# A change to a kernel

A Trainium2 kernel in raw Bass. Each change is traced through the code before it is run; then its result is given, and at the end why.

## The inputs

The reference program's inputs, by name, type and shape:

~~~text
L0_attn_x: float32 [1, 2048, 128]
L0_attn_w_qkv: float32 [128, 16, 192]
L0_attn_w_out: float32 [16, 64, 128]
L0_ffn_Wr: float32 [8, 128]
L0_ffn_br: float32 [8]
L0_ffn_W1: float32 [8, 512, 128]
L0_ffn_b1: float32 [8, 512]
L0_ffn_W2: float32 [8, 128, 512]
L0_ffn_b2: float32 [8, 128]
L0_c: float32 [1, 128]
L0_wmod: float32 [128, 768]
~~~

## The kernel

This version passes the check below. Parts that the changes do not touch are left out, as marked.

~~~python
from collections import deque, namedtuple
from contextlib import ExitStack
import concourse.bass as bass
from concourse import mybir
ALU = mybir.AluOpType
ACT = mybir.ActivationFunctionType
AX = mybir.AxisListType
F32 = mybir.dt.float32
F32R = mybir.dt.float32r
I32 = mybir.dt.int32
P = 128
BANK = 512
RING = 4
TURN_BANKS = 3
QG = 256
PAIRS = 8
GROUPS = 8
CHUNKS = 4
PT_SLOTS = 12
PV_BATCH = 11
SCORE_LEAD = 1.4
SCORE_TILES = 20.0
TAKE_ACT = -400.0
TAKE_DVE = 0.0
ADD_DVE = 0.0
PROJ_LEAD = 1
NE = 8
SMALLS_AT = 60000.0
W_LAND = 9500.0
BLANK_ROWS = 7
LN_EPS = 1e-5
MASKED = -2.38e38
LOWEST = -3.4e38
MOD_MIN = 0.25
HOP = 60.0
DRAIN = 180.0
DOUBLING = 2400.0
PUT = 3600.0
GET = 4800.0
PUTS = 4
SQUARE = 32
NEVER = 1e18
Step = namedtuple("Step", "kind key bank use")
def tiles_of(g):
    return 2 * g + 2
def chunks(g):
    return (tiles_of(g) + 3) // 4
def piece(g, r, c):
    tiles = 2 * g + r // 2 + 1
    starts = list(range(0, tiles, BANK // P)) + [tiles]
    if tiles > 1 and tiles % (BANK // P) == 1:
        starts[-2] -= 1
    return starts[c] * P, (starts[c + 1] - starts[c]) * P
def parts_of(p):
    return [(0, 4), (4, 4), (8, 4), (12, 4)] if p < PAIRS - 1 else [(0, 4), (4, 4), (8, 4), (12, 2), (14, 2)]
def groups_of(p, i):
    first, n = parts_of(p)[i]
    return range(first // 2, (first + n) // 2)
def group_before(p, g, n=1):
    i = p * GROUPS + g - n
    return (i // GROUPS, i % GROUPS) if i >= 0 else None
class Plan:
    IN_RING = ("score", "out", "proj", "back", "small", "turn2", "route", "rank", "total", "wturn")
    EMPTIES = {"top": "score", "lo": "proj", "value": "proj", "add": "out", "resid": "back", "smalls": "small",
               "mod2": "turn2", "pick": "route", "slots": "rank", "ends": "total", "wtake": "wturn"}
    def __init__(self):
        groups = [(p, g) for p in range(PAIRS) for g in range(GROUPS)]
        scores = [(p, g, r, c) for p, g in groups for r in range(4) for c in range(chunks(g))]
        turns = [(p, g, j) for p, g in groups for j in range(tiles_of(g))]
        parts = [(p, c) for p in range(PAIRS) for c in range(CHUNKS)]
        splits = [(p, c, j) for p, c in parts for j in range(2)]
        norms = [(p, i) for p in range(PAIRS) for i in range(len(parts_of(p)))]
        ends = [(PAIRS - 1, i) for i in range(len(parts_of(PAIRS - 1)))]
        keys = dict(score=scores, turn=turns, pv=turns, out=norms,
                    proj=[(p, c, j) for p, c in parts for j in range(3)], back=ends,
                    top=scores, exp=[(p, g, r) for p, g in groups for r in range(4)], take=turns,
                    hi=splits, lo=splits, value=parts, sum=groups, norm=norms,
                    add=norms, resid=ends,
                    small=[(0, 0)], smalls=[(0, 0)], fresh=ends, turn2=ends, mod2=ends, route=ends, pick=ends,
# ... lines 80 to 82 left out
        self.number = {key: i for i, key in enumerate(turns)}
        self.total = {kind: len(of) for kind, of in keys.items()}
        self.ahead = {kind: deque(of) for kind, of in keys.items()}
        self.done = {}
        self.uses = {}
        self.emptied = {}
        self.taken = {}
        self.mode = ""
        self.pe, self.act, self.dve = [], [], []
        clock = {"pe": 0.0, "act": 0.0, "dve": 0.0}
        while any(self.ahead.values()):
            engine = min(clock, key=lambda e: clock[e])
            now = clock[engine]
            soon = {kind: self.ready(kind, self.ahead[kind][0]) for kind in self.KINDS[engine] if self.ahead[kind]}
            kind = self.choose_pe(now, soon) if engine == "pe" else self.choose(engine, now, soon)
            if kind is None:
                later = [t for t in soon.values() if now < t < NEVER] + [max(t, now + 5.0) for e, t in clock.items() if e != engine]
                clock[engine] = min(later)
                assert now < 1e8
                continue
            key = self.ahead[kind].popleft()
            clock[engine] = end = now + self.took(kind, key, engine)
            self.finish(kind, key, engine, end)
        self.span = max(clock.values())
        self.sp = self.transfers()
        self.last_score = self.bank_of("score", *scores[-1])
        self.ring_uses = [len(range(b, len(self.uses), RING)) for b in range(RING)]
    BY_PART = ("norm", "add", "resid", "fresh", "mod2", "pick")
    CLOSING = ("out", "back", "turn2", "route", "rank", "total")
    KINDS = dict(pe=("score", "turn", "pv", "out", "proj", "back", "small", "turn2", "route", "rank", "total", "wturn"),
                 act=("hi", "value", "take", "exp", "mod2", "wtake"),
                 dve=("norm", "sum", "lo", "add", "resid", "top", "take", "smalls", "fresh", "pick", "slots", "ends"))
    FIRST = dict(act=("hi", "value"), dve=("sum", "norm", "lo"))
    BIAS = dict(act=dict(take=TAKE_ACT), dve=dict(take=TAKE_DVE, add=ADD_DVE))
    def at(self, kind, *key):
        return self.done.get((kind, key), NEVER)
    def ring_free(self):
        u = len(self.uses)
        return self.emptied.get(u - RING, NEVER) if u >= RING else 0.0
    def ready(self, kind, key):
        at, p, g = self.at, key[0], key[1]
        if kind == "score":
            return max([self.ring_free(), at("lo", p, g // 2, 0)] +
                       [at("lo", p, c, 1) + DOUBLING for c in range(g // 2 + 1)])
        if kind == "turn":
            n = self.number[key]
            free = self.taken.get(n - TURN_BANKS, NEVER) if n >= TURN_BANKS else 0.0
            return max([free] + [at("exp", p, g, r) for r in range(0 if key[2] <= 2 * g else 2, 4)])
        if kind == "pv":
            past = group_before(p, g) if key[2] == 0 and g % 2 == 0 else None
            return max(at("take", *key), at("value", p, key[2] // 4), at("norm", past[0], past[1] // 2) if past else 0.0)
        if kind == "out":
            return max(at("norm", p, g), self.ring_free())
        if kind == "back":
            return max(at("add", p, g), self.ring_free())
        if kind == "proj":
            last = (("score", p - 1, 2 * g + 1, 3, chunks(2 * g + 1) - 1), ("score", p - 1, GROUPS - 1, 3, g),
                    ("pv", p - 1, GROUPS - 1, 4 * g + 3))[key[2]]
            return max(self.ring_free(), at(*last) if p else 0.0)
        if kind == "top":
            past = group_before(p, g, 2)
            k0, w = piece(g, key[2], key[3])
            behind = 0.0
            if past and k0 < tiles_of(past[1]) * P:
                behind = at("turn", past[0], past[1], min((k0 + w) // P, tiles_of(past[1])) - 1)
            return max(at("score", *key), behind)
        if kind == "exp":
            return at("top", p, g, key[2], chunks(g) - 1)
        if kind == "take":
            n = self.number[key]
            return max(at("turn", *key), at("pv", *self.turns[n - PT_SLOTS]) if n >= PT_SLOTS else 0.0)
        if kind == "sum":
            return max(at("exp", p, g, r) for r in range(4))
        if kind == "norm":
            last = groups_of(p, g)[-1]
            i = p * CHUNKS + min(g, CHUNKS - 1) - 2
            return max([self.got(p, last), at("pv", p, last, tiles_of(last) - 1)] +
                       ([at("out", i // CHUNKS, i % CHUNKS)] if i >= 0 else []))
        if kind == "value":
            return at("proj", p, g, 2)
        if kind == "small":
            return max(SMALLS_AT, self.ring_free())
        if kind == "fresh":
            return at("resid", p, g)
        if kind == "total":
            return max(at("pick", p, len(parts_of(p)) - 1), self.ring_free())
        if kind == "wturn":
            free = max(at("pv", p, GROUPS - 1, tiles_of(GROUPS - 1) - 1),
                       at("turn", p, GROUPS - 2, tiles_of(GROUPS - 2) - 1) + W_LAND,
                       at("score", p, GROUPS - 1, 3, chunks(GROUPS - 1) - 1) + W_LAND)
            return max(free, self.ring_free())
        if kind in self.IN_RING:
            return max(at({"turn2": "fresh", "route": "mod2", "rank": "pick"}[kind], *key), self.ring_free())
        return at({"hi": "proj", "lo": "hi", "add": "out", "resid": "back", "smalls": "small", "mod2": "turn2",
                   "pick": "route", "slots": "rank", "ends": "total", "wtake": "wturn"}[kind], *key)
    def get_from(self, p, g):
        before = p * CHUNKS + g // 2 - 2
        free = self.at("norm", before // CHUNKS, before % CHUNKS) if before >= 0 else 0.0
        return max(self.at("sum", p, g) + PUT, free)
    def got(self, p, g):
        return self.get_from(p, g) + GET
    def transfers(self):
        steps = []
        for p in range(PAIRS):
            for g in range(GROUPS):
                steps.append((self.at("sum", p, g), "put", (p, g)))
                steps.append((self.get_from(p, g), "get", (p, g)))
            if p + 1 < PAIRS:
                steps.append((self.at("lo", p, 1, 1) + HOP, "qkv_weights", (p + 1,)))
                steps.append((max(self.at("lo", p, 2, 1), self.at("out", p - 1, CHUNKS - 1) if p else 0.0) + HOP,
                              "out_weights", (p + 1,)))
        rows = (NE - 1) * PAIRS * GROUPS // 4 * P + (PAIRS * 2 + NE - 1) * P
        self.blanks = [(i, min(i + BLANK_ROWS, rows // P)) for i in range(0, rows // P, BLANK_ROWS)]
        quiet = [(p, g) for p in range(PAIRS - 1) for g in range(GROUPS - 4, GROUPS - 1)]
        for (p, g), rows in zip(quiet, self.blanks):
            steps.append((self.get_from(p, g) + HOP, "blank", rows))
        assert len(quiet) >= len(self.blanks)
        order = [Step(kind, key, 0, 0) for _, kind, key in sorted(steps)]
        begun = [0, 0]
        for s in order:
            if s.kind in ("put", "get"):
                begun[s.kind == "get"] += 1
                assert begun[0] - begun[1] <= PUTS
        return order
    def bank_of(self, kind, *key):
        u = self.uses[kind, key]
        return u % RING, u // RING
    def took(self, kind, key, engine):
        whole = kind in ("turn", "pv", "take") and key[2] <= 2 * key[1]
        if engine == "pe":
            columns = self.mode == "pv"
            if kind == "pv":
                return (432.0 if whole else 218.0) + (0.0 if columns else 142.0)
            switch = 97.0 if columns else 0.0
            if kind == "score":
                return 2 * (max(piece(*key[1:])[1], 2 * P) / 2.4 + 18.0) + switch + (0.0 if self.mode == "score" else 50.0)
            if kind == "turn":
                return (436.0 if whole else 218.0) + switch + (56.0 if columns else 0.0)
            if kind == "wturn":
                return (870.0 if key[1] >= NE else 436.0) + switch
            if kind == "proj":
                return 866.0 + switch
            n = 1.0 if kind in ("small", "total") else parts_of(key[0])[key[1]][1] / 4.0
            return n * {"out": 862.0, "back": 436.0, "small": 200.0, "turn2": 436.0, "route": 440.0,
                        "rank": 700.0, "total": 400.0}[kind] + switch
        if kind == "top":
            return piece(*key[1:])[1] / 0.96 + 245.0 + (165.0 if key[3] == chunks(key[1]) - 1 else 0.0)
        if kind == "exp":
            return 0.84 * (2 * key[1] + key[2] // 2 + 1) * P + 477.0
        if kind == "take":
            return 150.0 + (BANK if whole else QG) / (1.2 if engine == "act" else 0.96)
        n = parts_of(key[0])[key[1]][1] / 4.0 if kind in self.BY_PART else 1.0
        return {"hi": 1190.0, "lo": 1384.0, "value": 580.0, "sum": 360.0, "norm": 160.0 + 530.0 * n,
                "add": 160.0 + 590.0 * n, "resid": 500.0 + 1700.0 * n, "smalls": 200.0, "fresh": 2400.0 + 1030.0 * n,
                "mod2": 240.0 + 530.0 * n, "pick": 800.0 + 1000.0 * n, "slots": 1200.0, "ends": 3300.0,
                "wtake": 590.0}[kind]
    def finish(self, kind, key, engine, end):
        bank = use = 0
        if kind in self.IN_RING:
            u = self.uses[kind, key] = len(self.uses)
            bank, use = u % RING, u // RING
        self.done[kind, key] = end + HOP + (DRAIN if engine == "pe" else 0.0)
        if engine == "pe":
            self.mode = kind
        if kind == "take":
            self.taken[self.number[key]] = end + HOP
        if kind in self.EMPTIES:
            filled = key + (2,) if kind == "value" else key
            self.emptied[self.uses[self.EMPTIES[kind], filled]] = end + HOP
        {"pe": self.pe, "act": self.act, "dve": self.dve}[engine].append(Step(kind, key, bank, use))
    def choose(self, engine, now, soon):
        for kind in self.FIRST[engine]:
            if soon.get(kind, NEVER) <= now:
                return kind
        bias = self.BIAS[engine]
        able = [(t + bias.get(kind, 0.0), kind) for kind, t in soon.items() if t <= now]
        return min(able)[1] if able else None
    def tiles_to(self, place):
        if place >= NEVER:
            return NEVER
        p, g = divmod(int(place), GROUPS)
        return p * GROUPS * (GROUPS + 1) + g * (g + 1) + (place - int(place)) * tiles_of(g)
    def choose_pe(self, now, soon):
        def able(kind):
            return soon.get(kind, NEVER) <= now
        def place(kind, steps_in):
            if not self.ahead[kind]:
                return NEVER
            key = self.ahead[kind][0]
            return key[0] * GROUPS + key[1] + steps_in(key)
        score_at = place("score", lambda k: (k[2] * chunks(k[1]) + k[3]) / (4.0 * chunks(k[1])))
        turn_at = place("turn", lambda k: k[2] / float(tiles_of(k[1])))
        waiting = 0
        for key in self.ahead["pv"]:
            if self.at("take", *key) > now:
                break
            waiting += 1
        due = NEVER
        if self.ahead["proj"]:
            p, c, _ = self.ahead["proj"][0]
            due = p * GROUPS + 2 * c - score_at
        early = score_at - turn_at < SCORE_LEAD and self.tiles_to(score_at) - self.tiles_to(turn_at) < SCORE_TILES
        order = [("pv", self.mode == "pv"), ("proj", due <= PROJ_LEAD), ("pv", waiting >= PV_BATCH),
                 ("out", True), ("back", True), ("rank", True), ("turn2", True), ("route", True), ("total", True),
                 ("small", True), ("score", early), ("turn", True), ("score", True), ("pv", True),
                 ("proj", due <= PROJ_LEAD + 2), ("wturn", True)]
        for kind, wanted in order:
            if wanted and able(kind):
                if kind == "wturn" and min(soon.get(k, NEVER) for k in self.CLOSING) < now + 500.0:
                    return None
                return kind
        return None
def adaln_block(nc, x, w_qkv, w_out, Wr, br, W1, b1, W2, b2, c_in, wmod, out):
    _, S, E = x.shape
    _, H, D3 = w_qkv.shape
    D = D3 // 3
    _, FF, _ = W1.shape
    T = S // P
    NC = S // BANK
    TPC = BANK // P
    FT = FF // P
    Q_SCALE = float(D) ** -0.5
    SLOTS = T + NE - 1
    CHOSEN = 4
    MEAN, RSTD, NUMBER, ROW = E, E + 1, E + 2, E + 3
    IN_SLOTS = 12
    NORMED = 4
    EARLY_STARTS = 4
    RSQRT_BITS, NEWTONS = float(0x5f3759df), 3
    B1_AT, B2_AT, W2_AT = FF, FF + FT, FF + FT + E
    EXPERT = W2_AT + FF
    assert E == P and D == 64 and Q_SCALE == 0.125 and FF == BANK
    plan = Plan()
    assert H == 2 * PAIRS and S == GROUPS * QG and NC == CHUNKS and W1.shape[0] == NE
    XROWS = (NE - 1) * S + SLOTS * P
    assert XROWS == P * plan.blanks[-1][1]
    with ExitStack() as ctx:
        def sb(name, shape, dt=F32):
            return ctx.enter_context(nc.sbuf_tensor(name, shape, dt))
        def sem(name):
            return ctx.enter_context(nc.semaphore(name))
# ... lines 324 to 328 left out
        probs = sb("probs", [P, 2, 4, S])
        pT = sb("pT", [P, PT_SLOTS, BANK])
        rinv_b = sb("rinv_b", [P, 2, BANK])
        oT = sb("oT", [P, 2, BANK])
        accT = sb("accT", [P, S])
        row_max = sb("row_max", [P, GROUPS, 4, 4])
# ... lines 335 to 338 left out
        ident = sb("ident", [P, P])
        causal = sb("causal", [P, BANK])
        after = probs[:].rearrange("p a r s -> p (a r s)")
        w2_rows = after[:, 0:NE * FF].rearrange("p (e f) -> p e f", e=NE)
        chosen = after[:, NE * FF:NE * FF + CHOSEN * W2_AT].rearrange("p (s c) -> p s c", s=CHOSEN)
        assert NE * EXPERT >= 4 * S and NE * FF + CHOSEN * W2_AT <= 4 * S
        b1_rows = sb("b1_rows", [NE * FT, P])
        wr_rows = sb("wr_rows", [NE, E])
# ... lines 347 to 372 left out
        earlier = sb("earlier", [P, P])
# ... lines 374 to 387 left out
        def table(n, width):
            first = table_end[0]
            table_end[0] = first + n * width
            return turned_all[:, first:first + n * width].rearrange("p (r c) -> p r c", c=width)
        PAD_E = NE // 2
# ... lines 393 to 404 left out
        spread_rows = nc.dram_tensor("spread_rows", [PAIRS * GROUPS, 4, P], F32).ap()
        x_sorted = nc.dram_tensor("x_sorted", [XROWS, ROW], F32).ap()
        with nc.sbuf_tensor("k_both", [P, NE * EXPERT], F32R) as k_both, \
                nc.sbuf_tensor("q_both", [P, 2, S], F32R) as q_both:
# ... lines 409 to 412 left out
        ps = ctx.enter_context(nc.psum_tensor("ps", [P, 8, BANK], F32))
# ... lines 414 to 417 left out
        ps_two = ps[:, 5:7, :]
        x_in = [sem(f"x_in{c}") for c in range(NC)]
        mod_in = sem("mod_in")
        small_in = sem("small_in")
# ... lines 422 to 441 left out
        hi_ready = sem("hi_ready")
        k_doubled = [sem(f"k_doubled{c}") for c in range(NC)]
        negmax_ready = sem("negmax_ready")
        rinv_set = sem("rinv_set")
# ... lines 446 to 452 left out
        pv_done = sem("pv_done")
        o_ready = sem("o_ready")
        picked = sem("picked")
        run_counted = sem("run_counted")
# ... lines 457 to 488 left out
        def own_half(h):
            return slice(D * h, D * h + D)
        block = ctx.enter_context(nc.Block())
        @block.sync
        def _(sp):
            def load_pair(pair):
                for j in range(3):
                    sp.dma_start(w_pair[:, pair % 2, j, :].rearrange("e (h d) -> e h d", h=2),
                                 w_qkv_pairs[pair, :, :, j * D:(j + 1) * D]).then_inc(w_in[pair % 2], 16)
            def load_out(pair):
                sp.dma_start(wo_pair[:, pair % 2, :], w_out_pairs[pair]).then_inc(wo_in[pair % 2], 16)
            for c in range(NC):
                sp.dma_start(x_sb[:, TPC * c:TPC * c + TPC, 0:E],
                             x_tiles[:, TPC * c:TPC * c + TPC, :]).then_inc(x_in[c], 16)
# ... lines 503 to 512 left out
            for s in plan.sp:
# ... lines 514 to 522 left out
                elif s.kind == "get":
                    g = s.key[1]
                    n, part = p * GROUPS + g, p * NC + g // 2
                    sp.wait_ge(spread_put[n % PUTS], 64 * (n // PUTS) + 64)
                    if part >= 2:
                        sp.wait_ge(o_ready, part - 1)
                    for h in range(2):
                        sp.dma_start(rinv_b[own_half(h), part % 2, QG * (g % 2):QG * (g % 2) + QG
                                            ].rearrange("p (u i) -> p u i", u=2),
                                     spread_rows[n:n + 1, h::2, :].broadcast_to([D, 2, P])
                                     ).then_inc(spread_in[part % 2 if n < PAIRS * GROUPS - 1 else 2], 16)
                elif s.kind == "qkv_weights":
                    if p >= 2:
                        v_bank, v_use = plan.bank_of("proj", p - 2, NC - 1, 2)
                        sp.wait_ge(bank_full[v_bank], v_use + 1)
                    load_pair(p)
                elif s.kind == "out_weights":
                    if p >= 2:
                        o_bank, o_use = plan.bank_of("out", p - 2, NC - 1)
                        sp.wait_ge(bank_full[o_bank], o_use + 1)
                    load_out(p)
# ... lines 544 to 555 left out
            def start_of(k):
                return sp.value_load(tile_start[0:1, k:k + 1], min_val=0, max_val=XROWS - P)
# ... lines 558 to 566 left out
            for k in range(4):
                sp.wait_ge(y_stored[k], 16 * len(range(k, SLOTS, 4)))
        @block.gpsimd
        def _(pool):
# ... lines 571 to 576 left out
            nc.gpsimd.affine_select(out=ident[:], in_=ident[:], compare_op=ALU.not_equal, fill=1.0,
                                    base=0, pattern=[[-1, P]], channel_multiplier=1).then_inc(ident_made, 1)
            nc.gpsimd.affine_select(out=causal[:, BANK - P:], in_=causal[:, BANK - P:], compare_op=ALU.is_ge, fill=MASKED,
                                    base=0, pattern=[[-1, P]], channel_multiplier=1).then_inc(ident_made, 1)
            nc.gpsimd.memset(blank[:, 0:NUMBER], 0.0).then_inc(blank_made, 1)
# ... lines 582 to 594 left out
            for p in range(PAIRS):
                for c in range(NC):
                    k_bank, k_use = plan.bank_of("proj", p, c, 1)
                    pool.wait_ge(bank_free[k_bank], k_use + 1)
                    cols = slice(c * BANK, (c + 1) * BANK)
                    for h in range(2):
                        if h:
# ... lines 602 to 604 left out
                        elif p:
                            pool.wait_ge(k_doubled[NC - 1], 2 * p)
                        nc.gpsimd.tensor_copy(k_split[h][own_half(1 - h), :, cols],
                                              k_split[h][own_half(h), :, cols]).then_inc(k_doubled[c], 1)
            pool.wait_ge(k_doubled[NC - 1], 2 * PAIRS)
            def scatter(i):
                first, n = parts_of(PAIRS - 1)[i]
                pool.wait_ge(slots_ready, i + 1)
                for t in range(first, first + n):
                    pool.indirect_dma_start(x_sorted, bass.IndirectOffsetOnAxis(slot[:, t:t + 1], 0),
                                            x_sb[:, t, :], None).then_inc(scattered, 16)
            pool.wait_ge(blanked, 16 * len(plan.blanks))
            for i in range(len(parts_of(PAIRS - 1)) - 1):
                scatter(i)
            s_bank, s_use = plan.last_score
# ... lines 620 to 637 left out
            nc.gpsimd.iota(tile_starts, pattern=[[P, SLOTS]], base=0, channel_multiplier=0,
                           allow_small_or_imprecise_dtypes=True).then_inc(tables_made, 1)
            scatter(len(parts_of(PAIRS - 1)) - 1)
            for k in range(SLOTS):
                pool.wait_ge(y_taken, k + 1)
                numbers = tile_in[:, k % IN_SLOTS, NUMBER:ROW].bitcast(I32)
                pool.indirect_dma_start(out_rows, bass.IndirectOffsetOnAxis(numbers, 0), tile_y[:, k % 4, :], None,
                                        bounds_check=S - 1, oob_is_err=False).then_inc(y_stored[k % 4], 16)
        @block.tensor
        def _(pe):
# ... lines 648 to 652 left out
            def turn_tokens(base, tiles):
                for c in range(NC):
                    pe.wait_ge(norm_ready, base + c + 1)
                    if c >= 2:
                        pe.wait_ge(h_ready, base + c - 1)
                    for t in range(TPC):
                        m = pe.transpose(ps_two[:, c % 2, P * t:P * t + P], tiles[:, TPC * c + t, :], ident[:])
                    m.then_inc(turn_full, 1)
            pe.wait_ge(ident_made, 5)
            turn_tokens(0, x_normed)
            pe.wait_ge(h_ready, NC)
            for s in plan.pe:
                p, g = s.key[0], s.key[1]
                if s.kind == "proj":
                    c, j = s.key[1], s.key[2]
                    if c == 0 and j == 0:
                        pe.wait_ge(w_in[p % 2], 48 * (p // 2) + 48)
                    if s.use:
                        pe.wait_ge(bank_free[s.bank], s.use)
                    if j < 2:
                        pe.matmul(ps_ring[:, s.bank, :], w_pair[:, p % 2, j, :], hT[:, c * BANK:(c + 1) * BANK],
                                  start=True, stop=True).then_inc(bank_full[s.bank], 1)
                    else:
                        for t in range(TPC):
                            m = pe.matmul(ps_ring[:, s.bank, P * t:P * t + P],
                                          hT[:, (TPC * c + t) * P:(TPC * c + t + 1) * P],
                                          w_pair[:, p % 2, 2, :], start=True, stop=True)
                        m.then_inc(bank_full[s.bank], 1)
                elif s.kind == "score":
                    r, c = s.key[2], s.key[3]
                    if g % 2 == 0 and r == 0 and c == 0:
                        pe.wait_ge(k_doubled[g // 2], 2 * p + 2)
                        q_bank, q_use = plan.bank_of("proj", p, g // 2, 0)
                        pe.wait_ge(bank_free[q_bank], q_use + 1)
                    if s.use:
                        pe.wait_ge(bank_free[s.bank], s.use)
                    k0, w = piece(g, r, c)
                    w = max(w, 2 * P)
                    q0 = (2 * g + r // 2) * P
                    for part in range(2):
                        m = pe.matmul(ps_ring[:, s.bank, 0:w], q_split[r % 2][:, q0:q0 + P],
                                      k_split[r % 2][:, part, k0:k0 + w], start=(part == 0), stop=(part == 1))
                    m.then_inc(bank_full[s.bank], 1)
                elif s.kind == "turn":
                    j, n = s.key[2], plan.number[s.key]
                    if j == 0:
                        pe.wait_ge(exp_done, 4 * (p * GROUPS + g) + 4)
                    if n >= TURN_BANKS:
                        pe.wait_ge(turn_taken[n % TURN_BANKS], n // TURN_BANKS)
                    for r in range(0 if j <= 2 * g else 2, 4):
                        m = pe.transpose(ps_turn[:, n % TURN_BANKS, P * r:P * r + P],
                                         probs[:, g % 2, r, j * P:j * P + P], ident[:])
                    m.then_inc(rows_turned, 1)
                elif s.kind == "pv":
                    j, n = s.key[2], plan.number[s.key]
                    if j == 0 and g % 2 == 0 and p + g:
                        pe.wait_ge(o_ready, p * NC + g // 2)
                    if j % TPC == 0:
                        v_bank, v_use = plan.bank_of("proj", p, j // TPC, 2)
                        pe.wait_ge(bank_free[v_bank], v_use + 1)
                    pe.wait_ge(turn_taken[n % TURN_BANKS], n // TURN_BANKS + 1)
                    u0 = 0 if j <= 2 * g else 1
                    o_half = QG * (g % 2)
                    turned = pT[:, n % PT_SLOTS, :].rearrange("p (u h i) -> p u h i", u=2, h=2)
                    for h in range(2):
                        m = pe.matmul(ps_o[D * h:D * h + D, o_half + P * u0:o_half + QG], v_sb[:, j, D * h:D * h + D],
                                      turned[:, u0:2, h, :], start=(j == 0), stop=(j == 2 * g + 1),
                                      skip_group_check=True)
                    m.then_inc(pv_done, 1)
                elif s.kind == "out":
                    i = s.key[1]
                    first, n = parts_of(p)[i]
                    half, width = first % TPC * P, n * P
                    if i == 0:
                        pe.wait_ge(wo_in[p % 2], 16 * (p // 2) + 16)
                    pe.wait_ge(o_ready, p * NC + i + 1)
                    if s.use:
                        pe.wait_ge(bank_free[s.bank], s.use)
                    pe.matmul(ps_ring[:, s.bank, 0:width], wo_pair[:, p % 2, :],
                              oT[:, (p * NC + first // TPC) % 2, half:half + width],
                              start=True, stop=True).then_inc(bank_full[s.bank], 1)
                elif s.kind == "back":
                    i = s.key[1]
                    first, n = parts_of(p)[i]
                    o_bank, o_use = plan.bank_of("out", p, i)
                    pe.wait_ge(bank_free[o_bank], o_use + 1)
                    pe.wait_ge(bank_free[s.bank], s.use)
                    for t in range(n):
                        m = pe.transpose(ps_ring[:, s.bank, P * t:P * t + P],
                                         accT[:, (first + t) * P:(first + t + 1) * P], ident[:])
                    m.then_inc(bank_full[s.bank], 1)
                elif s.kind == "small":
                    pe.wait_ge(small_in, 32)
                    pe.wait_ge(bank_free[s.bank], s.use)
                    pe.transpose(ps_ring[:, s.bank, 0:NE * FT], b1_rows[:], ident[0:NE * FT, 0:NE * FT])
                    pe.transpose(ps_ring[:, s.bank, NE * FT:NE * FT + NE], wr_rows[:],
                                 ident[0:NE, 0:NE]).then_inc(bank_full[s.bank], 1)
                elif s.kind == "turn2":
                    i = s.key[1]
                    first, n = parts_of(p)[i]
                    pe.wait_ge(norm_ready, NC + i + 1)
                    pe.wait_ge(bank_free[s.bank], s.use)
                    for t in range(n):
                        m = pe.transpose(ps_ring[:, s.bank, P * t:P * t + P], x_normed[:, first + t, :], ident[:])
                    m.then_inc(bank_full[s.bank], 1)
                elif s.kind == "route":
                    i = s.key[1]
                    first, n = parts_of(p)[i]
                    pe.wait_ge(sort_made, 3)
                    pe.wait_ge(br_in, 16)
# ... lines 763 to 773 left out
                elif s.kind == "rank":
                    i = s.key[1]
                    first, n = parts_of(p)[i]
                    pe.wait_ge(bank_free[s.bank], s.use)
                    if i:
# ... lines 779 to 790 left out
                elif s.kind == "total":
                    last = len(parts_of(p)) - 1
                    first, n = parts_of(p)[last]
                    pe.wait_ge(picked, last + 1)
                    pe.wait_ge(bank_free[s.bank], s.use)
# ... lines 796 to 819 left out
            for b in range(TURN_BANKS):
                pe.wait_ge(turn_taken[b], len(range(b, plan.total["turn"], TURN_BANKS)))
            pe.wait_ge(chosen_known, 1)
            def turn_tile(k):
                pe.wait_ge(tile_normed, k + 1)
                if k >= 2:
                    pe.wait_ge(tile_h_ready, k - 1)
                pe.transpose(ps_two[:, k % 2, 0:P], tile_normal[:, k % NORMED, :], ident[:]).then_inc(tile_turned, 1)
            def hidden(k):
                pe.wait_ge(tile_h_ready, k + 1)
                pe.wait_ge(expert_copied, k + 1)
                if k >= 2:
                    pe.wait_ge(hid_ready, k - 1)
                for f in range(FT):
                    m = pe.matmul(ps_five[:, k % 2, f * P:(f + 1) * P], chosen[:, k % CHOSEN, f * P:(f + 1) * P],
                                  tile_hT[:, k % 2, :], start=True, stop=True)
                m.then_inc(hid_full, 1)
            def output(k):
                expert = pe.value_load(tile_expert[0:1, k:k + 1], min_val=0, max_val=NE - 1)
                pe.wait_ge(hid_ready, k + 1)
                if k >= 2:
                    pe.wait_ge(y_taken, k - 1)
                for f in range(FT):
                    m = pe.matmul(ps_five[:, 2 + k % 2, 0:E], hidT[:, k % 4, f, :],
                                  experts[:, bass.ds(expert, 1), W2_AT + f * E:W2_AT + (f + 1) * E
                                          ].rearrange("p a c -> p (a c)"), start=(f == 0), stop=(f == FT - 1))
                m.then_inc(y_full, 1)
# ... lines 847 to 856 left out
        def _(act):
            act.wait_ge(mod_in, 32)
            act.activation(c_exp[:], c_col[:], ACT.Exp, scale=-1.0).then_inc(c_exp_done, 1)
            def take_h(base, scale_col, bias_col):
                act.wait_ge(var_ready, 1)
                act.activation(std[:], var_eps[:], ACT.Sqrt).then_inc(sqrt_done, 1)
                act.wait_ge(mod_done, 1)
                for c in range(NC):
                    act.wait_ge(turn_full, base + c + 1)
                    act.activation(hT[:, c * BANK:(c + 1) * BANK], ps_two[:, c % 2, :], ACT.Identity,
                                   bias=mod[:, bias_col:bias_col + 1],
                                   scale=mod[:, scale_col:scale_col + 1]).then_inc(h_ready, 1)
            take_h(0, 6, 0)
            for s in plan.act:
                p, g = s.key[0], s.key[1]
                if s.kind == "hi":
# ... lines 873 to 875 left out
                    for h in range(2):
                        dst = q_split[h] if j == 0 else k_split[h][:, 0, :]
                        m = act.mul(dst[own_half(h), c * BANK:(c + 1) * BANK], ps_ring[own_half(h), bank, :],
                                    Q_SCALE if j == 0 else 1.0)
                    m.then_inc(hi_ready, 1)
                elif s.kind == "value":
                    c = s.key[1]
                    bank, use = plan.bank_of("proj", p, c, 2)
# ... lines 884 to 886 left out
                elif s.kind == "exp":
# ... lines 888 to 890 left out
                    act.activation(row, row, ACT.Exp, bias=neg_max[:, g, r:r + 1],
                                   accum_out=row_sum[:, g, r:r + 1]).then_inc(exp_done, 1)
                elif s.kind == "take":
                    j, n = s.key[2], plan.number[s.key]
                    act.wait_ge(rows_turned, n + 1)
                    if n >= PT_SLOTS:
                        act.wait_ge(pv_done, n - PT_SLOTS + 1)
                    lo = 0 if j <= 2 * g else QG
                    act.copy(pT[:, n % PT_SLOTS, lo:BANK],
                             ps_turn[:, n % TURN_BANKS, lo:BANK]).then_inc(turn_taken[n % TURN_BANKS], 1)
                elif s.kind == "mod2":
                    first, n = parts_of(p)[s.key[1]]
                    bank, use = plan.bank_of("turn2", *s.key)
                    act.wait_ge(bank_full[bank], use + 1)
# ... lines 905 to 913 left out
            def modulate(k):
                act.wait_ge(tile_turned, k + 1)
                if k >= 2:
                    act.wait_ge(hid_full, k - 1)
                act.activation(tile_hT[:, k % 2, :], ps_two[:, k % 2, 0:P], ACT.Identity,
                               bias=mod[:, 3:4], scale=mod[:, 7:8]).then_inc(tile_h_ready, 1)
            def rectify(k):
                act.wait_ge(hid_full, k + 1)
                if k >= 4:
                    act.wait_ge(y_full, k - 3)
                for f in range(FT):
                    m = act.activation(hidT[:, k % 4, f, :], ps_five[:, k % 2, f * P:(f + 1) * P], ACT.Relu,
                                       bias=chosen[:, k % CHOSEN, B1_AT + f:B1_AT + f + 1])
                m.then_inc(hid_ready, 1)
# ... lines 928 to 933 left out
        def _(dve):
            chained = [0]
            def link(ins):
                chained[0] += 1
                ins.then_inc(dve_chain, 1)
                dve.wait_ge(dve_chain, chained[0])
            dve.memset(br_row[:], 0.0).then_inc(br_cleared, 1)
            dve.wait_ge(c_exp_done, 1)
            link(dve.tensor_scalar(c_den[:], c_exp[:], 1.0, None, ALU.add))
            link(dve.reciprocal(c_rec[:], c_den[:]))
            dve.tensor_tensor(c_silu[:], c_rec[:], c_col[:], ALU.mult).then_inc(silu_done, 1)
            def take_stats(tiles, loads=None):
                for t in tiles:
                    if loads and t % TPC == 0:
                        dve.wait_ge(loads[t // TPC], 16)
                    m = dve.bn_stats(stats[:, t, :], x_sb[:, t, 0:E])
                link(m)
                for t in tiles:
                    m = dve.bn_aggr(mean_var[:, t, :], stats[:, t, :])
                link(m)
            def normalise():
                dve.tensor_scalar(var_eps[:], mean_var[:, :, 1], LN_EPS, None, ALU.add).then_inc(var_ready, 1)
                dve.wait_ge(var_ready, 1)
                dve.wait_ge(sqrt_done, 1)
# ... lines 958 to 971 left out
            dve.tensor_copy(gb_raw, ps_o[:, E:2 * E])
            dve.tensor_scalar(mod[:, 7:8], mod[:, 4:5], 1.0, None, ALU.add)
            link(dve.tensor_scalar(mod[:, 6:7], mod[:, 1:2], 1.0, None, ALU.add))
            gates = ((gate_a, ga_sign[:], ga_size[:], mod[:, 2:3]), (gate_b, gb_sign, gb_size, gb_raw))
            for gate, sign, size, g in gates:
# ... lines 977 to 981 left out
            for gate, sign, size, g in gates:
                m = dve.tensor_scalar(size, size, MOD_MIN, None, ALU.max)
            link(m)
            for gate, sign, size, g in gates:
# ... lines 986 to 993 left out
            for s in plan.dve:
                p, g = s.key[0], s.key[1]
                if s.kind == "lo":
                    c, j = s.key[1], s.key[2]
                    bank, use = plan.bank_of("proj", p, c, j)
                    dve.wait_ge(hi_ready, 2 * (p * NC + c) + j + 1)
                    cols = slice(c * BANK, (c + 1) * BANK)
                    for h in range(2):
                        whole = ps_ring[own_half(h), bank, :]
                        if j == 0:
                            m = dve.scalar_tensor_tensor(
                                out=q_split[h][own_half(1 - h), cols], in0=whole, scalar=Q_SCALE,
                                in1=q_split[h][own_half(h), cols].bitcast(F32), op0=ALU.mult, op1=ALU.subtract)
                        else:
                            m = dve.tensor_tensor(k_split[h][own_half(h), 1, cols], whole,
                                                  k_split[h][own_half(h), 0, cols].bitcast(F32), ALU.subtract)
                    m.then_inc(bank_free[bank], 1)
                elif s.kind == "top":
# ... lines 1012 to 1017 left out
                    if past and k0 < tiles_of(past[1]) * P and (r == 0 or (r == 2 and c == n - 1)):
                        over = min((k0 + w) // P, tiles_of(past[1])) - 1
                        dve.wait_ge(rows_turned, plan.number[past + (over,)] + 1)
                    row = probs[:, g % 2, r, k0:k0 + w]
                    highest = row_max[:, g, r, c:c + 1]
# ... lines 1023 to 1025 left out
                    else:
                        dve.tensor_tensor_reduce(row, ps_ring[:, bank, 0:w], causal[:, BANK - w:], 1.0, LOWEST,
                                                 ALU.add, ALU.max, highest).then_inc(bank_free[bank], 1)
                        dve.wait_ge(bank_free[bank], use + 1)
                        dve.tensor_reduce(neg_max[:, g, r:r + 1], row_max[:, g, r, 0:n], AX.X, ALU.max,
# ... lines 1031 to 1039 left out
                elif s.kind == "take":
                    j, n = s.key[2], plan.number[s.key]
                    dve.wait_ge(rows_turned, n + 1)
                    if n >= PT_SLOTS:
                        dve.wait_ge(pv_done, n - PT_SLOTS + 1)
                    lo = 0 if j <= 2 * g else QG
                    dve.tensor_copy(pT[:, n % PT_SLOTS, lo:BANK],
                                    ps_turn[:, n % TURN_BANKS, lo:BANK]).then_inc(turn_taken[n % TURN_BANKS], 1)
                elif s.kind == "norm":
                    c = s.key[1]
# ... lines 1050 to 1055 left out
                    else:
                        dve.wait_ge(spread_in[part % 2], 64 * (part // 2) + 16 * n)
                    if part >= 2:
                        o_bank, o_use = plan.bank_of("out", (part - 2) // NC, (part - 2) % NC)
                        dve.wait_ge(bank_full[o_bank], o_use + 1)
                    cols = slice(first % TPC * P, (first % TPC + n) * P)
                    dve.tensor_tensor(oT[:, part % 2, cols], ps_o[:, cols], rinv_b[:, part % 2, cols],
                                      ALU.mult).then_inc(o_ready, 1)
                elif s.kind == "add":
                    first, n = parts_of(p)[s.key[1]]
# ... lines 1066 to 1071 left out
                    else:
                        dve.scalar_tensor_tensor(out=part, in0=ps_ring[:, bank, 0:n * P], scalar=gate_a[:, 0:1],
                                                 in1=part, op0=ALU.mult, op1=ALU.add).then_inc(bank_free[bank], 1)
                elif s.kind == "resid":
                    first, n = parts_of(p)[s.key[1]]
# ... lines 1077 to 1171 left out
            def expert_of(k):
                return dve.value_load(tile_expert[0:1, k:k + 1], min_val=0, max_val=NE - 1)
            def copy_expert(expert, slot_no):
                dve.tensor_copy(chosen[:, slot_no:slot_no + 1, :],
                                experts[:, bass.ds(expert, 1), 0:W2_AT]).then_inc(expert_copied, 1)
            for i in range(CHOSEN):
                copy_expert(expert_of(i), i)
            def normalise_tile(k):
                if k >= NORMED:
                    dve.wait_ge(tile_turned, k - NORMED + 1)
                dve.wait_ge(tile_read[k % IN_SLOTS], 16 * (k // IN_SLOTS) + 16)
                row = tile_in[:, k % IN_SLOTS, :]
                dve.tensor_scalar(tile_normal[:, k % NORMED, :], row[:, 0:E], row[:, MEAN:MEAN + 1],
                                  row[:, RSTD:RSTD + 1], ALU.subtract, ALU.mult).then_inc(tile_normed, 1)
# ... lines 1186 to 1202 left out
_INS = ['L0_attn_x', 'L0_attn_w_qkv', 'L0_attn_w_out', 'L0_ffn_Wr', 'L0_ffn_br', 'L0_ffn_W1', 'L0_ffn_b1',
        'L0_ffn_W2', 'L0_ffn_b2', 'L0_c', 'L0_wmod']
_OUTS = [((1, 2048, 128), 'float32')]
def kernel(**inputs):
# ... lines 1207 to 1212 left out
    for name in _INS:
        a = _np.ascontiguousarray(inputs[name])
        arrays[f"in_{name}_dram"] = a
        args.append(nc.dram_tensor(f"in_{name}_dram", a.shape, _mybir.dt.from_np(a.dtype), kind="ExternalInput").ap())
    for i, (shape, dtype) in enumerate(_OUTS):
        dt = _mybir.dt.from_np(_np.dtype(dtype))
        args.append(nc.dram_tensor(f"out_{i}_dram", shape, dt, kind="ExternalOutput").ap())
# ... lines 1220 to 1224 left out
~~~

## The check

Each version is built for the chip and then run in the instruction-level simulator with its race detector on. The run must end, and the outputs must be finite and agree with the reference within bounds. A version can fail by a data race, a semaphore race, a deadlock, NaN or inf, wrong values, a read of memory that it has not written, or a refusal by the build. The simulator fills memory that was never written with NaN and refuses most reads of bytes that still belong to an earlier tile.

## Change 1, to the kernel above

~~~diff
--- before.py
+++ after.py
@@ -16,14 +16,14 @@
 PAIRS = 8
 GROUPS = 8
 CHUNKS = 4
-PT_SLOTS = 12
-PV_BATCH = 11
-SCORE_LEAD = 1.4
-SCORE_TILES = 20.0
-TAKE_ACT = -400.0
+PT_SLOTS = 16
+PV_BATCH = 14
+SCORE_LEAD = 1.6
+SCORE_TILES = 99.0
+TAKE_ACT = -1500.0
 TAKE_DVE = 0.0
-ADD_DVE = 0.0
-PROJ_LEAD = 1
+ADD_DVE = 2000.0
+PROJ_LEAD = 2
 NE = 8
 SMALLS_AT = 60000.0
 W_LAND = 9500.0
@@ -212,12 +212,12 @@
         if engine == "pe":
             columns = self.mode == "pv"
             if kind == "pv":
-                return (432.0 if whole else 218.0) + (0.0 if columns else 142.0)
-            switch = 97.0 if columns else 0.0
+                return (428.0 if whole else 215.0) + (0.0 if columns else 92.0)
+            switch = 50.0 if columns else 0.0
             if kind == "score":
-                return 2 * (max(piece(*key[1:])[1], 2 * P) / 2.4 + 18.0) + switch + (0.0 if self.mode == "score" else 50.0)
+                return 2 * (max(piece(*key[1:])[1], 2 * P) / 2.4 + 20.0) + switch
             if kind == "turn":
-                return (436.0 if whole else 218.0) + switch + (56.0 if columns else 0.0)
+                return (436.0 if whole else 218.0) + switch + (50.0 if columns else 0.0)
             if kind == "wturn":
                 return (870.0 if key[1] >= NE else 436.0) + switch
             if kind == "proj":
@@ -226,11 +226,11 @@
             return n * {"out": 862.0, "back": 436.0, "small": 200.0, "turn2": 436.0, "route": 440.0,
                         "rank": 700.0, "total": 400.0}[kind] + switch
         if kind == "top":
-            return piece(*key[1:])[1] / 0.96 + 245.0 + (165.0 if key[3] == chunks(key[1]) - 1 else 0.0)
+            return piece(*key[1:])[1] / 0.96 + 78.0 + (190.0 if key[3] == chunks(key[1]) - 1 else 0.0)
         if kind == "exp":
-            return 0.84 * (2 * key[1] + key[2] // 2 + 1) * P + 477.0
+            return 0.834 * (2 * key[1] + key[2] // 2 + 1) * P + 290.0
         if kind == "take":
-            return 150.0 + (BANK if whole else QG) / (1.2 if engine == "act" else 0.96)
+            return (BANK if whole else QG) / 1.2 + 40.0 if engine == "act" else (BANK if whole else QG) / 0.96 + 70.0
         n = parts_of(key[0])[key[1]][1] / 4.0 if kind in self.BY_PART else 1.0
         return {"hi": 1190.0, "lo": 1384.0, "value": 580.0, "sum": 360.0, "norm": 160.0 + 530.0 * n,
                 "add": 160.0 + 590.0 * n, "resid": 500.0 + 1700.0 * n, "smalls": 200.0, "fresh": 2400.0 + 1030.0 * n,
~~~

### Trace

1. The diff, hunk by hunk.
 - Constants. `PT_SLOTS` 12→16 (the `pT` tile, its slot index, the `pv_done` thresholds). `PV_BATCH`, `SCORE_LEAD`, `SCORE_TILES` and `PROJ_LEAD` (the PE order from `choose_pe`). `TAKE_ACT` and `ADD_DVE` (which of ACT and DVE gets a take, and where an add falls).
 - `took`, PE part: estimated durations of pv, score, turn and switches.
 - `took`, ACT/DVE part: estimates for top, exp and take.
 No instruction, wait or increment is edited. What can change is `pT`'s size, and the instruction orders with the bank and use numbers derived from them.

2. `pT` as a ring. Writers: `act.copy(pT[:, n % PT_SLOTS, lo:BANK]` and its DVE twin, after `wait_ge(pv_done, n - PT_SLOTS + 1)`. Reader: pv n through `pT[:, n % PT_SLOTS, :]`, after `turn_taken[n % TURN_BANKS]` reaches `n // TURN_BANKS + 1`.
 - n=0: slot 0, no wait; pv waits `turn_taken[0]`≥1.
 - n=16: slot 0, waits `pv_done`≥1, so pv 0 has completed.
 - One pair has 2+4+...+16=72 tiles, so the last n is 575: slot 15, waits `pv_done`≥560, which is pv 559, also slot 15.
 The `pv` list is the `turns` list and only PE increments `pv_done`, so the count names one instruction. A half tile writes 256:512 and pv with `u0 = 1` reads exactly that half. All uses take the same constant, so the ring closes.

3. Space. `pT` grows from 24 to 32 KiB per partition. Printed tiles: probs 65,536; pT 32,768; rinv_b and oT 8,192; accT 8,192; k_both 8·1156·4=36,992; q_both 16,384; small ones near 5 KB. That is about 173 KB, against roughly 208 KiB usable, as the Trainium skill's SBUF page gives it. `x_sb`, `hT`, `v_sb`, `x_normed`, the pair weights and `turned_all` are declared in left-out lines, and which of them alias is not shown. The total cannot be formed; a residual risk of a refusal stays.

4. Turn banks with takes moved between engines. Could the two engines' increments of one `turn_taken` sem be confused? Turn n waits `turn_taken[n % 3]`≥n//3 before refilling. For n=4: bank 1, ≥1, that is take 1. Take n+3 needs `rows_turned`≥n+4, whose transpose waited for take n. Increments on one sem are therefore a chain, whichever engine makes each.

5. The order as a source of deadlock. `Plan` advances clocks and emits a step only when `ready` is met; the three lists come from one timeline. Printed waits compared with `ready`: score (ring, k doubled, q lo), turn (exp, taken), pv (take, value, norm at j=0 and even g), out (norm, ring), norm (get, pv, out two parts back). Each printed wait has its counterpart, so a topological order exists for any durations. Wrong estimates cost time only. `PV_BATCH`=14 is below 16 slots, and `("pv", True)` remains as a fallback.

6. `PROJ_LEAD`=2. Can projection for pair p overwrite operands that pair p-1 still reads? `ready` gates q on `("score", p - 1, 2 * g + 1, 3, ...)`, k on the last group's score, v on `("pv", p - 1, GROUPS - 1, 4 * g + 3)`. Each of those is therefore earlier in PE's list than the projection. The Trainium skill's TensorE page says matmuls start and complete in program order, so `bank_full` of the projection implies the old reads ended. The K doubling on Pool waits `bank_free[k_bank]`, which is later still. The gates do not contain the lead.

7. Weights on SP. `qkv_weights` for p+1 sorts at lo(p,1,1)+60. proj(p+1,0,0) lies after all of proj(p,3,*) and at least five ring uses after proj(p,2,1), whose bank is emptied by lo(p,2,1), later on DVE than lo(p,1,1). So PE cannot wait for a load that SP placed behind something needing that projection. `w_pair` reuse waits for proj(p-2) V through `bank_full`.

8. The build assert `begun[0] - begun[1] <= PUTS`. Scores may now run farther ahead; could five puts be open?
 - Suppose norm(p-1,3) is late. pv(p,0,0) waits for it, so takes reach relative tile 15 and turns 18. top(p,5) needs `turn(p,3,7)`, relative 2+4+6+7=19, which is blocked. Sums stop at (p,4). gets (p,0),(p,1) depend only on norm(p-1,2), which pv(p-1,6,0) required. Open for that reason: groups 2, 3, 4, so three.
 - sum(p,6) needs turn(p,4,9), relative 29, hence pv 10 at least; pv 6 is (p,2,0), which needs norm(p,0). So gets 4 and 5 are unblocked by norm by then.
 - Latency alone: five sums inside 3600 ns. Group 0's exps take about 2·397+2·504=1.8 us, group 1's about 2.7 us, later ones more. At most three fit.
 The limit of 4 holds. It also keeps `spread_put[n % 4]` to one put at a time: put n+4 cannot sort before get n.

9. `probs` reuse under a larger score lead. top waits `rows_turned` for `past`, two groups back in the same half. For (p,2), r=0, c=0: k0=0, w=512, past (p,0) has 2 tiles, over=1, so turn (p,0,1) and every older turn is done; later pieces follow on DVE. For (p,0), past is (p-1,6), same half. The waits carry real tile numbers, so `SCORE_TILES`=99 cannot skip them.

10. `row_sum[:, g]` rewritten a pair later: sum is first in `FIRST` for DVE and ready eight groups before top(p+1,g), whose result exp needs. `oT` and `rinv_b`: get waits `o_ready`≥part-1, norm waits `bank_full` of out part-2. `ADD_DVE` moves add only; the bank stays held until its `bank_free`.

11. PSUM ring: `bank` and `use` are renumbered by the new order, and every reader looks them up with `plan.bank_of`. PE waits `bank_free[s.bank]`≥s.use before filling. No literal bank number depends on the old order.

12. The end phase. wturn is placed after pv(7,7) in the plan; its loads and the waits around `last_score` are partly left out. norm(7,3) can read half of `ps_o` while pv(7,7) writes the other half of the same bank; the wait in front of that norm is partly left out as well. Neither dependence is edited, but the order around both can shift, so some risk remains.

13. Weighing. No printed dependency rests on the tuned numbers: waits take indices from the plan or from `PT_SLOTS`. Ranked risks: a refusal over 8 KiB of extra SBUF, then an end-phase order in unseen lines. The riskiest new access is the take into slot n % 16, closed by `wait_ge(pv_done, n - PT_SLOTS + 1)`. The forecast is that the version passes.

Verdict before the run: it passes the check (chance of passing: 77 in 100).

### Result

The version failed with a data race.

~~~text
PsumBankConflict: PSUM bank conflict (core 0): DVE READ(ps) and the earlier PE WRITE(ps) both use PSUM bank 7, partitions 0-31, and nothing orders them: the earlier instruction is PE instruction #4867 and engine DVE is only synchronized with PE instructions through #4856.
Prior Instruction I-8559 :  PE Matmult wait:S[turn_taken1]>=189 out=[dt.float32@ps_set+3840:[[4096, 64], [1, 256]]] in=[dt.float32@pT_set+2560:[[8192, 128], [256, 2], [1, 128]], dt.float32@v_sb_set+640:[[2048, 128], [1, 64]]] start_tensor_calc=False stop_tensor_calc=False tile_size=(128, 64) tile_position=(0, 0) 
Current Instruction I-15577 : DVE TensorTensor wait:S[bank_full3]>=180 out=[dt.float32@oT_set+512:[[1024, 128], [1, 256]]] in=[dt.float32@ps_set+3584:[[4096, 128], [1, 256]], dt.float32@rinv_b_set+512:[[1024, 128], [1, 256]]] op=AluOpType.mult  update:S[o_ready]++1
~~~

## Trying a fix

Step 12 found it: norm(7,3) reads columns 0-255 of bank 7 for `oT`, while PE #4867, pv(7,7,5) (`turn_taken1`≥189, slot 5), writes columns 256-511. DVE knows PE only through #4856. Holding pv(7,7,0) for that norm, in plan and code, keeps the split part early.

~~~diff
--- before.py
+++ after.py
@@ -130,5 +130,6 @@
             return max([free] + [at("exp", p, g, r) for r in range(0 if key[2] <= 2 * g else 2, 4)])
         if kind == "pv":
-            past = group_before(p, g) if key[2] == 0 and g % 2 == 0 else None
+            opens = g % 2 == 0 or (p, g) == (PAIRS - 1, GROUPS - 1)
+            past = group_before(p, g) if key[2] == 0 and opens else None
             return max(at("take", *key), at("value", p, key[2] // 4), at("norm", past[0], past[1] // 2) if past else 0.0)
         if kind == "out":
@@ -706,6 +707,6 @@
                 elif s.kind == "pv":
                     j, n = s.key[2], plan.number[s.key]
-                    if j == 0 and g % 2 == 0 and p + g:
-                        pe.wait_ge(o_ready, p * NC + g // 2)
+                    if j == 0 and p + g and (g % 2 == 0 or (p, g) == (PAIRS - 1, GROUPS - 1)):
+                        pe.wait_ge(o_ready, p * NC + (g + 1) // 2)
                     if j % TPC == 0:
                         v_bank, v_use = plan.bank_of("proj", p, j // TPC, 2)
~~~

For pv(7,7,0) the wait is `o_ready`≥28+4=32, the increment of norm(7,3); even groups keep their counts. That norm needs pv(7,6,13) and the get of (7,6), neither of which needs group 7's pv. All sixteen group 7 takes wait at most for pv 559, so no cycle forms. The plan carries the same gate. The remaining risk is a shifted end phase in left-out lines, or another race that this one hid. Chance of passing: 82 in 100.

The patched version passed the check.

The run confirms that the check passes with the new wait; the patched version was not run on a chip. The patch cures the fault, because the write now waits for the read's completion. It gives up the overlap of group 7's pv with the wait for norm(7,3); every tuned constant stays. The plan gate and the PE wait were tested together, so neither is proven alone. The printed code shows no other place to mend.

## Why change 1 failed

The deciding rule is on the Trainium skill's PSUM page: two engines on one bank × quadrant collide even at disjoint columns. The guard's `g % 2 == 0` gave pv(7,7,0) no wait on `o_ready`, so before the change only the planned order, through waits set for other steps, kept the read and the writes apart. On a chip an overlap raises `PSUM_COLLISION` and mostly corrupts the read, so `oT` would be wrong (not run).

The trace in hindsight. Step 12 named the right pair of accesses, then left it as residual risk because the wait before the norm is partly unseen. The PE side is fully printed: the guard gives group 7 no wait on `o_ready`, and `ready` for the norm stops at `groups_of(p, g)[-1]`, which is group 6.

Step 13's "No printed dependency rests on the tuned numbers" is therefore false. The same lines stand in the passing kernel; the plan's output is not printed, so the order that protected it is not shown. The changed constants and estimates removed that order.

Step 5 matched existing waits with plan gates, which tests for deadlock but cannot reveal a missing wait. Its "Wrong estimates cost time only" is false for the same reason: the estimates set the order, and here the order decided whether any chain of waits lay between the two accesses. Its "Each printed wait has its counterpart" is also not true of `out`: the code waits for `wo_in`, and `ready` for `out` holds only the norm and the ring. That gap played no part in this failure. Step 11 covered the ring banks and passed over `ps_o`. Step 9 has a wrong number: for (p,2), r=0, c=0 there are five tiles, so `starts[-2] -= 1` in `piece` moves the cut and w is 384, not 512; over=1 and the step's conclusion stay. The arithmetic of steps 2 and 3 holds.

To carry over. When a change only retunes a planned order, check that any two accesses by different engines to one PSUM bank and quadrant are ordered by waits that hold in every order the plan can emit, and not only in the old schedule, especially where the last iteration splits its parts more finely than the parity test in the guard assumes.
